# A change to a kernel

A Trainium2 kernel in raw Bass. Each change is traced through the code before it is run; then its result is given, and at the end why.

## The inputs

The reference program's inputs, by name, type and shape:

~~~text
L0_attn_x: float32 [8, 512, 128]
L0_attn_Wq: float32 [128, 1024]
L0_attn_bq: float32 [1024]
L0_attn_Wk: float32 [128, 64]
L0_attn_bk: float32 [64]
L0_attn_Wv: float32 [128, 64]
L0_attn_bv: float32 [64]
L0_attn_Wo: float32 [1024, 128]
L0_attn_bo: float32 [128]
L0_ffn_gate_w: float32 [128, 8]
L0_ffn_gate_b: float32 [8]
L0_ffn_w1: float32 [8, 128, 128]
L0_ffn_b1: float32 [8, 128]
L0_ffn_w2: float32 [8, 128, 128]
L0_ffn_b2: float32 [8, 128]
L0_ffn_w3: float32 [8, 128, 128]
L0_ffn_b3: float32 [8, 128]
~~~

## The kernel

This version passes the check below. Parts that the changes do not touch are left out, as marked.

~~~python
from contextlib import ExitStack
import concourse.bass as bass
from concourse import mybir
F32 = mybir.dt.float32
F32R = mybir.dt.float32r
ALU = mybir.AluOpType
ACT = mybir.ActivationFunctionType
AX = mybir.AxisListType
P = 128
EPS = 1e-5
def wait(engine, semaphore, value):
    if isinstance(value, int) and value <= 0:
        return
    engine.wait_ge(semaphore, value)
def at(start, count=1):
    return slice(start, start + count) if isinstance(start, int) else bass.ds(start, count)
def macaron_kernel(nc, x, Wq, bq, Wk, bk, Wv, bv, Wo, bo, gate_w, gate_b, w1, b1, w2, b2, w3, b3, out):
    B, S, D = x.shape
    E = gate_w.shape[1]
    DK = Wk.shape[1]
    H = Wq.shape[1] // DK
    TPB = S // P
    NT = B * TPB
    NCH = H * DK // P
    SLOT = 32
    GROUPS = B // TPB
    QUADS = H // TPB
# ... lines 28 to 30 left out
    NQ = B * QUADS
# ... lines 32 to 34 left out
    with ExitStack() as ctx:
# ... lines 36 to 50 left out
        R_B1, R_B2, R_B3, R_BQ, R_BO, R_BK, ROWS = 0, E, 2 * E, 3 * E, 3 * E + NCH, 3 * E + NCH + 1, 3 * E + NCH + 2
        bcol = sb("bcol", [P, ROWS])
        nb1 = sb("nb1", [P, E])
        nb3 = sb("nb3", [P, E])
# ... lines 55 to 57 left out
        stats = sb("stats", [P, NT, 6])
# ... lines 59 to 73 left out
        US = sb("sum_picksT", [P, 2, PAIRS, 2, S])
        picksT = US[:, 0, :, :, :].rearrange("p c h s -> p (c h s)").rearrange("p (u b t) -> p u b t", u=2, b=B)
        t1 = xn[:, :, :, :].rearrange("p u j d -> p u (j d)")
        t2 = sb("t2", [P, 2, S])
        VB = t2[:, 1, :].rearrange("p (j d) -> p j d", j=TPB)
        wraw = [picksT[:, 0, :, :].rearrange("p b t -> p (b t)"), picksT[:, 1, :, :].rearrange("p b t -> p (b t)"),
# ... lines 80 to 87 left out
        R = sb("R", [P, 3 * E, S], F32R)
        QH = [R[:, r:r + PAIRS, :] for r in (0, PAIRS, 14, 16)]
        QL = [R[:, r:r + PAIRS, :] for r in (2 * PAIRS, 3 * PAIRS, 18, 20)]
        XA = R[:, 2 * TPB:2 * TPB + 2, :]
        KH = R[:, 2 * TPB + 2:2 * TPB + 4, :]
# ... lines 93 to 102 left out
        OT = sb("OT_xnT", [P, NCH, S])
# ... lines 104 to 123 left out
        MR = sb("MR", [P, 2, PAIRS, S], F32R)
        xh = R[:, 0:E, :]
        xl = R[:, E:2 * E, :]
# ... lines 127 to 129 left out
        h2h, h2l = (R[:, 2 * E + 2 * k:2 * E + 2 * k + 2, :] for k in range(2, 4))
# ... lines 131 to 141 left out
        s_wl = sem("weights_low")
# ... lines 143 to 145 left out
        s_gb = sem("gate_bias_loaded")
# ... lines 147 to 150 left out
        s_bc = sem("bias_columns")
        s_nb = sem("negated_b1_b3")
        s_stats = sem("token_stats")
# ... lines 154 to 156 left out
        def ffn_sems(f):
            names = ("xn_done", "xn_transposed", "xnT_ready", "logits_done", "lgs_rows", "largest", "gate_exp", "sum_inverted",
                     "probs_ready", "probs_transposed", "probs_taken", "wtk_ready", "picks_transposed", "wT_ready",
                     "ind_taken", "wsum_done", "wd_written", "l1_done", "l2_done", "l3_done", "relu2_done", "l3_drained",
# ... lines 161 to 163 left out
        F = [ffn_sems(0), ffn_sems(1)]
        s_wb = [sem(f"wb_loaded{e}") for e in range(E)]
        s_choice = sem("gate_chain")
        s_b2m, s_b2 = sem("W2_b1_product"), sem("b2_shifted")
# ... lines 168 to 187 left out
        def ring_table():
            uses, drained_by = {}, []
            def use(name, *drains):
                assert name not in uses
                uses[name] = len(drained_by)
                drained_by.append(drains)
# ... lines 194 to 200 left out
        use0, slot0, wait_drained0 = ring_table()
        use, slot, wait_drained = ring_table()
# ... lines 203 to 234 left out
        def full_steps(g):
            b, i = g // QUADS, g % QUADS
            steps = ["q", "q2"] if g % 2 == 0 and g + 2 < NQ else []
# ... lines 238 to 250 left out
            return len([step for step in full_steps(g) if step not in ("turn", "weigh", "gate1")]) > 0
# ... lines 252 to 278 left out
        for g in range(1, NQ):
# ... lines 280 to 282 left out
            for what in full_steps(g):
# ... lines 284 to 293 left out
                elif what == "first_turns":
                    use("first_turns", (F[1]["x_low"], 2))
# ... lines 296 to 304 left out
        TAIL = {0: [("reciprocals", NQ - 1), ("turn", 2), ("normal", 3)],
                1: [("turn", 3), ("normal", 4)],
                2: [("scale", NQ - 1), ("turn", 4), ("normal", 5)],
                3: [("out", B - 1), ("turn", 5), ("logits", 4), ("normal", 6)],
                4: [("turn", 6), ("logits", 5)],
                5: [("moments", 8), ("logits", 6), ("root", 8)],
                6: [("invert", 8), ("normal", 7)],
                7: [("turn", 7)],
                8: [("logits", 7), ("largest", 1), ("exp", 1)],
                9: [("invert_sum", 1), ("probs", 1)],
                10: [("turn_probs", 1), ("choose", 0)],
# ... lines 316 to 334 stand in the diff
            else:
                steps = []
# ... lines 337 to 345 stand in the diff
            return b + 1 if f else b + 1 - TPB
        UNIT_USES = {"layer1": lambda f, u: [(F[f]["h1_ready"], u + 1)], "layer2": lambda f, u: [(F[f]["relu2_done"], 2 * u + 2)],
                     "layer3": lambda f, u: [(F[f]["l3_drained"], u + 1)], "sums": lambda f, g: [(s_sz, NQ)],
                     "turn": lambda f, b: [(F[f]["x_high"], b + 1)],
                     "logits": lambda f, b: [(F[f]["lgs_rows"], rows_count(f, b))],
# ... lines 351 to 363 stand in the diff
                use0((kind, arg), *UNIT_USES[kind](0, arg))
        for kind, arg in unit_steps(1):
            if kind in UNIT_USES:
                use(("late", kind, arg), *UNIT_USES[kind](1, arg))
        def unit_pair(f, kind, arg):
            return ring[slot(("late", kind, arg)) if f else slot0((kind, arg))]
        def wait_unit(engine, f, kind, arg):
            if f:
                wait_drained(engine, ("late", kind, arg))
            else:
                wait_drained0(engine, (kind, arg))
        def expert_pair(f, layer, u):
# ... lines 376 to 381 stand in the diff
                 slice(NT // 2, NT - TPB), slice(NT - TPB, NT)]
        BY_POOL = ((1, 2, 3, 4), (1, 4))
        def by_dve(f):
            return [b for b in range(B) if b not in BY_POOL[f]]
        def copied(f, b):
            return len(BY_POOL[0]) * f + BY_POOL[f].index(b) + 1
        @block.sync
        def _(sp):
            def load_x(b):
                sp.dma_start(xs[:, TPB * b:TPB * (b + 1), :], x[b].rearrange("(p j) d -> p j d", p=P)).then_inc(s_x[b], 16)
            def load_split(k):
                src = Wq if k == 3 else (w1, w2, w3)[k].rearrange("e d o -> d e o")
                dst = wraw[k] if k == 3 else wraw[k].rearrange("p (e o) -> p e o", e=E)
# ... lines 395 to 404 left out
            for b in range(TPB, B):
# ... lines 406 to 416 left out
            def send_weights(f, g, turned):
                s = F[f]
                sp.wait_ge(s["wT_ready"], g + 1)
# ... lines 420 to 450 left out
            def place_max_row(g):
                wait(sp, s_mt, g + 2)
# ... lines 453 to 455 left out
            def spread_sums(g):
                wait(sp, s_sz, g + 1)
                wait(sp, s_rc, g)
# ... lines 459 to 461 left out
            def send_reciprocals(g):
                wait(sp, s_rc, g + 1)
                sp.dma_start(rzd[g % 2].rearrange("u c (q r) -> (u c q) r", q=16), rc).then_inc(s_rzd, 16)
                wait(sp, s_rzd, 16 * (g + 1))
                wait(sp, s_sc, g - 1)
# ... lines 467 to 469 left out
            def attention():
                sp.wait_ge(s_wl, 4)
# ... lines 472 to 492 left out
            sp.wait_ge(s_out, 16 * B)
        @block.gpsimd
        def _(pool):
# ... lines 496 to 499 left out
            def add_exp(g, c):
                for t in range(1, TPB):
                    pool.wait_ge(s_exp, UNITS * g + TPB * c + t + 1)
                    if t == 1:
                        wait(pool, s_sf, g - 1)
# ... lines 505 to 508 left out
                    pool.tensor_tensor(US[:, g % 2, c, :, :], first, PU[:, TPB * c + t, :, :], ALU.add).then_inc(s_ua, 1)
            def xa_low(b):
                pool.wait_ge(s_xtd, b + 1)
                pool.wait_ge(s_xah, b + 1)
                pool.tensor_tensor(XA[:, 1, :], xaT, XA[:, 0, :].bitcast(F32), ALU.subtract).then_inc(s_xal, 1)
            def q_rest(g):
                for c in range(PAIRS):
                    pool.wait_ge(s_qc, PAIRS * g + c + 1)
                    pool.wait_ge(s_qh, PAIRS * g + c + 1)
                    pool.tensor_tensor(QL[g % len(QL)][:, c, :], q_whole(g)[:, c, :], QH[g % len(QH)][:, c, :].bitcast(F32), ALU.subtract
                                       ).then_inc(s_ql, 1)
            def add_bias(b):
# ... lines 521 to 524 left out
                pool.tensor_tensor(xb, xb, wTs[:, :].unsqueeze(1).to_broadcast([P, TPB, D]), ALU.add).then_inc(s_xb, 1)
            def weight_low(k):
# ... lines 527 to 529 left out
                pool.tensor_tensor(lo, wraw[k], hi.bitcast(F32), ALU.subtract).then_inc(s_wl, 1)
            def x_low(f, b):
                s = F[f]
                pool.wait_ge(s["x_high"], b + 1)
                pool.tensor_tensor(xl[:, b, :], xnT(f, b), xh[:, b, :].bitcast(F32), ALU.subtract).then_inc(s["x_low"], 1)
            def minus_ones():
                pool.memset(NEG[:, :].bitcast(F32), 0.0).then_inc(s_neg, 1)
                for par in range(2):
                    pool.wait_ge(s_neg, par + 1)
                    pool.memset(NEG[DK * par:DK * par + 1, :].bitcast(F32), -1.0).then_inc(s_neg, 1)
# ... lines 540 to 549 stand in the diff
                split2(0, 0)
            def split2(f, u):
                s, (high, low) = F[f], h2_of(u)
                for k in range(1 if u >= NU - 2 else 2):
                    pool.wait_ge(s["h2_high"], 2 * u + k + 1)
                    pool.tensor_tensor(low[:, k, :], t2[:, k, :], high[:, k, :].bitcast(F32), ALU.subtract
                                       ).then_inc(s["h2_ready"], 1)
            def units(f):
                for stage, arg in unit_steps(f):
                    if stage == "layer2":
                        split2(f, arg)
                    elif stage == "turn":
                        x_low(f, arg)
            def add_update(f, b):
                pool.wait_ge(s_uc, copied(f, b))
                xb = xs[:, TPB * b:TPB * (b + 1), :].rearrange("p j d -> p (j d)")
                pool.tensor_tensor(xb, xb, wb1[:, b - 1, :], ALU.add).then_inc(s_u, 1)
# ... lines 567 to 590 left out
        def _(pe):
            def warm(bank, count):
                for _ in range(count):
                    pe.transpose(bank[:, 0:P], ident[:, :], ident[:, :])
# ... lines 595 to 597 left out
            pe.transpose(head_pair("rows")[:, 0, 0:ROWS], brow[:, :], ident[0:ROWS, 0:ROWS]).then_inc(s_bt, 1)
            def product(pair, layer, e, high, low, low_ready=None):
# ... lines 600 to 603 left out
                for k in range(2):
                    if low_ready is not None:
                        pe.wait_ge(*low_ready(k))
                    mm = pe.matmul(pair[:, k, :], whi[:, layer, e, :], low[:, k, :], start=False, stop=True)
                return mm
            def layer1(f, u):
                s, p, e = F[f], u // E, u % E
                pe.wait_ge(s["x_low"], 2 * (p + 1))
                pe.wait_ge(s_wl, 1)
                wait_unit(pe, f, "layer1", u)
                product(expert_pair(f, 1, u), 0, e, xh[:, 2 * p:2 * p + 2, :], xl[:, 2 * p:2 * p + 2, :]).then_inc(s["l1_done"], 1)
            def layer2(f, u):
                s = F[f]
                pe.wait_ge(s["h1_high"], u + 1)
                pe.wait_ge(s_wl, 2)
                wait_unit(pe, f, "layer2", u)
                pair, e = expert_pair(f, 2, u), u % E
                for k in range(2):
# ... lines 622 to 624 left out
                    pe.matmul(pair[:, k, :], whi[:, 1, e, :], h1l[u % 2][:, k, :], start=False, stop=True).then_inc(s["l2_done"], 1)
            def layer3(f, u):
# ... lines 627 to 630 left out
                pe.wait_ge(s["h2_high"], 2 * u + 2)
                pe.wait_ge(s_wl, 3)
                wait_unit(pe, f, "layer3", u)
                if u == NU - 2:
                    product(expert_pair(f, 3, u), 2, u % E, h2h, h2l, lambda k: (s["h2_tail"], 1) if k else (s["h2_ready"], 2 * u + 1)
                            ).then_inc(s["l3_done"], 1)
                    return
                product(expert_pair(f, 3, u), 2, u % E, h2h, h2l, lambda k: (s["h2_ready"], 2 * u + k + 1)).then_inc(s["l3_done"], 1)
            def last_layer3(f, u):
# ... lines 640 to 643 left out
                for k in range(2):
                    pe.wait_ge(s["h2_high"], 2 * u + k + 1)
# ... lines 646 to 649 left out
                    else:
                        pe.wait_ge(s["h2_ready"], 2 * (NU - 1))
                    pe.matmul(pair[:, k, :], whi[:, 2, e, :], low[:, k, :], start=False, stop=True).then_inc(s["l3_done"], 1)
# ... lines 653 to 656 left out
            def logits(f, b, bank):
# ... lines 658 to 660 left out
            def turn_probs(f, g, bank):
# ... lines 662 to 664 left out
            def turn_weights(f, g, bank):
                s = F[f]
                pe.wait_ge(s["wtk_ready"], g + 1)
                pe.transpose(bank, wtk[:, g, :, :].rearrange("p e t -> p (e t)"), ident[:, :]).then_inc(s["picks_transposed"], 1)
            def turn_indicators(bank):
                for g in range(GROUPS):
                    mm = pe.transpose(bank[:, P * g:P * (g + 1)], ind[:, TPB * TPB * g:TPB * TPB * (g + 1), :].rearrange("p t e -> p (t e)"),
                                      ident[:, :])
                return mm
            def head():
                warm(turned_bank(2), 8)
                for b in range(TPB):
                    if b % 2 == 0:
                        wait_drained0(pe, ("turns", b))
                    turn_x(0, b, turned_bank(b))
                pe.wait_ge(s_gb, 16 * (1 + TPB))
# ... lines 681 to 699 stand in the diff
                    mm = pe.transpose(bank[:, P * k:P * (k + 1)], columns(k), ident[:, :])
                return mm
            def early_gate(g, n):
                s = F[1]
                wait_drained(pe, ("gate", g, n))
                for kind, b in EARLY[g, n]:
                    bank = early_bank(g, n, kind)
                    if kind == "logits":
# ... lines 708 to 712 left out
                    elif kind == "probs":
                        pe.wait_ge(s["probs_ready"], 1)
                        turn(bank, lambda k: GW[1][0]["prs"][:, P * k:P * (k + 1)]).then_inc(s["probs_transposed"], 1)
                    else:
                        turn_weights(1, 0, bank[:, 0:P])
# ... lines 718 to 721 left out
                    pe.wait_ge(s["xn_done"], b + 1)
                    turn(ring[slot("first_turns")][:, b, :], lambda k: xn[:, b, k, :]).then_inc(s["xn_transposed"], 1)
            def units(f):
                s = F[f]
                for stage, arg in unit_steps(f):
                    if stage == "layer1":
                        layer1(f, arg)
                    elif stage == "layer2":
# ... lines 730 to 735 stand in the diff
                        if stage == "sums":
                            sums(arg, bank)
                        elif stage == "turn":
                            turn_x(f, arg, bank)
                        elif stage == "logits":
                            logits(f, arg, bank)
                        elif stage == "out":
                            out_proj(arg, bank)
                        elif stage == "turn_probs":
                            turn_probs(f, arg, bank)
                        elif stage == "picks":
                            turn_weights(f, arg, bank[:, 0:P])
# ... lines 748 to 750 left out
            def update(f):
                s = F[f]
                warm(expert_pair(f, 2, NU - 1)[:, 0, :], 14 if f else 10)
# ... lines 754 to 756 left out
                for b in range(B - 2 if f == 0 else B):
                    apply_update(f, b)
            def apply_update(f, b):
# ... lines 760 to 767 left out
                rows = slice(SLOT * (b % TPB), SLOT * (b % TPB + 1))
                pe.matmul(bank[:, :], indT[rows, b // TPB, :], VB[rows].rearrange("p j d -> p (j d)"), start=True, stop=True,
                          tile_position=(rows.start, 0)).then_inc(s["update_done"], 1)
            def x_turn(b, bank):
                pe.wait_ge(s_axn, b + 1)
                for j in range(TPB):
                    mm = pe.transpose(bank[:, P * j:P * (j + 1)], xn[:, 0, j, :], ident[:, :])
                mm.then_inc(s_xt, 1)
# ... lines 776 to 778 left out
            def v_proj(b, bank):
                for j in range(TPB):
                    mm = pe.matmul(bank[:, DK * j:DK * (j + 1)], xaT[:, P * j:P * (j + 1)], wvs[:, :], start=True, stop=True)
                mm.then_inc(s_vf, 1)
# ... lines 783 to 794 left out
            def scores_for_max(g, u):
# ... lines 796 to 802 left out
                for par in range(2):
                    rows = slice(DK * par, DK * (par + 1))
                    mm = pe.matmul(banks[:, par, :], QH[g % len(QH)][rows, c, P * j:P * (j + 1)], KH[rows, g // QUADS % 2, :],
                                   start=True, stop=True)
                mm.then_inc(s_s, 1)
            def scores(g, u):
# ... lines 809 to 831 left out
                for par, rows in both:
                    mm = pe.matmul(banks[:, par, :], less[rows, :], MR[rows, g % 2, c, :], start=False, stop=True)
                mm.then_inc(s_st, 1)
            def sums(g, bank):
                pe.wait_ge(s_ua, (TPB - 1) * PAIRS * (g + 1))
                for par in range(2):
                    for c in range(PAIRS):
                        row = SLOT * (PAIRS * par + c)
                        mm = pe.matmul(bank[row:row + SLOT, :], ones[:, 0:SLOT], US[:, g % 2, c, par, :], start=True, stop=True,
                                       tile_position=(0, row))
                mm.then_inc(s_sf, 1)
# ... lines 843 to 853 left out
            def weigh(g, c, t):
# ... lines 855 to 857 left out
                for row in range(0, P, SLOT):
                    par, d = row // DK, row % DK
                    mm = pe.matmul(weigh_bank(g, c)[row:row + SLOT, :], Vn[:, g // QUADS % 2, t, d:d + SLOT],
                                   PU[:, TPB * c + t, par, :], start=(t == 0), stop=(t == TPB - 1), tile_position=(0, row))
                mm.then_inc(s_pv, 1)
            def out_proj(b, bank):
# ... lines 864 to 866 left out
                for j in range(TPB):
                    tokens = slice(P * j, P * (j + 1))
                    for c in range(NCH):
                        mm = pe.matmul(bank[:, tokens], OT[:, c, tokens], wos[:, c, :], start=(c == 0), stop=(c == NCH - 1))
                mm.then_inc(s_op, 1)
            def attention():
# ... lines 873 to 879 left out
                pe.wait_ge(s_wl, 4)
                pe.wait_ge(s_uc, copied(0, 3))
                for what, g, u in first_order():
# ... lines 883 to 897 left out
                    else:
# ... lines 899 to 903 left out
                        elif (g, u) == (0, 2):
                            pe.wait_ge(F[0]["x_updated"], by_dve(0).index(B - 1) + 1)
# ... lines 906 to 909 left out
                for g in range(1, NQ):
# ... lines 911 to 916 left out
                    for step in full_steps(g):
                        if step == "q":
                            q_proj(g + 2)
                        elif step == "q2":
                            q_proj(g + 3)
                            if i == 2 and b + 1 < B:
# ... lines 923 to 947 left out
                                k_proj(b + 1, misc_bank(g, "k"))
                            if turns_x(g):
                                x_turn(b + 1, misc_bank(g, "x_turn"))
            head()
            units(0)
            update(0)
            attention()
            units(1)
# ... lines 956 to 961 stand in the diff
                if u == NU - 1:
                    for k in range(2):
                        act.wait_ge(s["l2_done"], 2 * u + k + 1)
                        if k:
                            act.wait_ge(s["h2_tail"], 1)
                        else:
                            act.wait_ge(s["h2_ready"], 2 * (u - 1) + 1)
                        act.activation(t2[:, k, :], expert_pair(f, 2, u)[:, k, :], ACT.Relu, bias=bcol[:, e:e + 1]
                                       ).then_inc(s["relu2_done"], 1)
                        act.wait_ge(s["relu2_done"], 2 * u + k + 1)
# ... lines 972 to 984 stand in the diff
            def exp_again():
                act.activation(gst[:, 1, 3:4], epsb[:, 0:1], ACT.Exp, scale=-1.0)
            def root(k):
                act.wait_ge(s_var, k + 1)
                act.activation(std[:, PARTS[k]], mv[:, PARTS[k], 1], ACT.Sqrt, bias=epsb[:, 0:1]).then_inc(s_std, 1)
            def take_x(f, b, bank):
                s = F[f]
                act.wait_ge(s["xn_transposed"], b + 1)
                act.copy(xnT(f, b), bank).then_inc(s["xnT_ready"], 1)
                act.copy(xh[:, b, :], bank).then_inc(s["x_high"], 1)
            def scaled_probs(f, g):
                s, prs = F[f], GW[f][g]["prs"]
                act.wait_ge(s["sum_inverted"], g + 1)
                act.activation(prs, prs, ACT.Identity, scale=gst[:, g, 2:3]).then_inc(s["probs_ready"], 1)
            def head():
                s = F[0]
                for r, a in ((R_B1, b1), (R_B2, b2), (R_B3, b3), (R_BQ, bq.rearrange("(c p) -> c p", p=P)),
                             (R_BO, bo.rearrange("(c p) -> c p", p=P))):
                    act.dma_start(brow[r:r + a.shape[0], :], a).then_inc(s_rows, 16)
                for c in range(2):
                    act.dma_start(brow[R_BK:R_BK + 1, DK * c:DK * (c + 1)], bk.rearrange("(c p) -> c p", p=DK)).then_inc(s_rows, 16)
                root(0)
# ... lines 1007 to 1016 stand in the diff
                def x_high(b):
# ... lines 1018 to 1041 stand in the diff
                act.activation(GW[f][b // TPB]["lgs"][rows, :], bank[rows, :], ACT.Identity, bias=gbc[rows, 0:1]).then_inc(s["lgs_rows"], 1)
            def gate_exp(f, g):
                s = F[f]
                act.wait_ge(s["largest"], g + 1)
                act.activation(GW[f][g]["prs"], GW[f][g]["lgs"], ACT.Exp, bias=gst[:, g, 0:1], accum_out=gst[:, g, 1:2]
                               ).then_inc(s["gate_exp"], 1)
            def attention_normal(b):
                act.wait_ge(s_nmr, 2 if b == 0 else 3 if b < 3 else 4)
                wait(act, s_xt, b)
                if b == B - 1:
                    act.wait_ge(s_et, TPB - 1)
                normal(b, s_axn, 0)
            def normal(b, done, home=None):
                for j in range(TPB):
                    t = TPB * b + j
                    ins = act.activation(xn[:, b % 2 if home is None else home, j, :], xs[:, t, :], ACT.Identity, bias=nmr[:, t:t + 1], scale=rstd[:, t:t + 1])
                ins.then_inc(done, 1)
            def early_normal(b):
                act.wait_ge(s_nmr, 5)
                if b < 2:
                    act.wait_ge(s_vf, B - 1)
                else:
                    act.wait_ge(s_et, b - 1)
                normal(b, s_en)
            def first_normals():
                act.wait_ge(s_vf, B)
                act.wait_ge(s_nmr, 5)
                for b in range(2):
                    normal(b, F[1]["xn_done"])
            def early_gate(g, n):
                s = F[1]
                for kind, b in EARLY.get((g, n), []):
                    bank = early_bank(g, n, kind)
                    if kind == "logits":
                        logit_rows(1, b, bank)
                    elif kind == "turn":
                        act.wait_ge(s_et, b + 1)
                        act.copy(exT, bank).then_inc(s_ex, 1)
                    elif kind == "picks":
                        act.wait_ge(s["picks_transposed"], 1)
                        act.wait_ge(s_xb, B)
                        act.copy(GW[1][0]["wT"], bank[:, 0:P]).then_inc(s["wT_ready"], 1)
            def units(f):
                s = F[f]
                moments_of = {2: 5, 3: 5, 7: 7} if f else {b: 1 for b in range(TPB, B)}
                for stage, arg in unit_steps(f):
# ... lines 1088 to 1091 left out
                    elif stage == "normal":
                        act.wait_ge(s_nmr, moments_of.get(arg, 6))
                        wait(act, s["xn_transposed"], arg - 1)
                        normal(arg, s["xn_done"])
                    elif stage == "turn":
                        if f:
                            act.wait_ge(s_sf, NQ)
                            if arg >= TPB + 2:
                                act.wait_ge(s["x_low"], arg - TPB + 1)
# ... lines 1101 to 1109 left out
                    elif stage == "picks":
                        bank = unit_pair(f, stage, arg)[:, 0, :]
                        act.wait_ge(s["picks_transposed"], 3)
                        act.copy(GW[f][1]["wT"], bank[:, 0:P]).then_inc(s["wT_ready"], 1)
                        act.copy(indT.rearrange("p g t -> p (g t)"), bank[:, P:3 * P]).then_inc(s["ind_taken"], 1)
            def x_turned(b, bank):
                act.wait_ge(s_xt, b + 1)
                act.copy(xaT, bank).then_inc(s_xtd, 1)
                act.copy(XA[:, 0, :], bank).then_inc(s_xah, 1)
            def k_high(b, bank):
                act.wait_ge(s_kf, b + 1)
                act.activation(KH[:, b % 2, :], bank, ACT.Identity, bias=bcol[:, R_BK:R_BK + 1]).then_inc(s_kh, 1)
# ... lines 1122 to 1132 left out
            def exponent(g, u):
# ... lines 1134 to 1141 left out
                act.activation(PU[:, u, :, :], ring[slot(("scores", g, u))][:, :, :], ACT.Exp, scale=SCALE).then_inc(s_exp, 1)
            def take_sums(g, bank):
                act.wait_ge(s_sf, g + 1)
                wait(act, s_zc, 16 * HPQ * g)
                act.copy(SZ[:, :], bank).then_inc(s_sz, 1)
            def take_pair(g, c):
                act.wait_ge(s_pv, UNITS * g + TPB * (c + 1))
                wait(act, s_sc, g - 1)
                act.copy(OZ[:, g % 2, c, :], weigh_bank(g, c)).then_inc(s_oz, 1)
            def copy_update(f, b):
                act.wait_ge(F[f]["update_done"], b + 1)
                act.copy(wb1[:, b - 1, :], update_banks[b % len(update_banks)][:, :]).then_inc(s_uc, 1)
            def attention():
                act.activation(gst[:, 1, 3:4], epsb[:, 0:1], ACT.Sqrt)
                copy_update(0, 1)
                act.activation(NEG4, ones[:, :], ACT.Identity, scale=-1.0).then_inc(s_neg4, 1)
# ... lines 1158 to 1170 left out
                for g in range(NQ):
# ... lines 1172 to 1184 left out
                    if g == NQ - 1:
                        for b2 in range(2):
                            act.wait_ge(F[1]["xn_transposed"], b2 + 1)
                            act.copy(xh[:, b2, :], ring[slot("first_turns")][:, b2, :]).then_inc(F[1]["x_high"], 1)
# ... lines 1189 to 1222 left out
        def _(dve):
            for t in (gws, gbc, vacc):
                ins = dve.memset(t[tuple(slice(None) for _ in t.shape)], 0.0)
            ins.then_inc(s_zero, 1)
# ... lines 1227 to 1231 left out
            def ln_link(ins):
                ln_count[0] += 1
                ins.then_inc(s_ln, 1)
                dve.wait_ge(s_ln, ln_count[0])
            def tile_stats(b):
                for j in range(TPB):
                    ins = dve.bn_stats(stats[:, at(TPB * b + j), :].rearrange("p o k -> p (o k)"),
                                       xs[:, at(TPB * b + j), :].rearrange("p o d -> p (o d)"))
                return ins
            def moments(k):
                for t in range(PARTS[k].start, PARTS[k].stop):
                    ins = dve.bn_aggr(mv[:, t, :], stats[:, t, :])
                ins.then_inc(s_var, 1)
            def split1_high(f, u):
                s, e = F[f], u % E
                dve.wait_ge(s["l1_done"], u + 1)
                wait(dve, s["l2_done"], 2 * (u - 1))
                dve.tensor_scalar(h1h[u % 2], expert_pair(f, 1, u)[:, :, :], nb1[:, e:e + 1], None, ALU.max).then_inc(s["h1_high"], 1)
            def split1_low(f, u):
                s, e = F[f], u % E
                z = expert_pair(f, 1, u)[:, :, :]
                dve.wait_ge(s["h1_high"], u + 1)
                dve.scalar_tensor_tensor(out=h1l[u % 2], in0=z, scalar=nb1[:, e:e + 1], in1=h1h[u % 2].bitcast(F32), op0=ALU.max,
                                         op1=ALU.subtract).then_inc(s["h1_ready"], 1)
            def split1(f, u):
                split1_high(f, u)
                split1_low(f, u)
            def split2_second(f, u):
                s, (high, low) = F[f], h2_of(u)
                dve.wait_ge(s["h2_high"], 2 * u + 2)
                dve.tensor_tensor(low[:, 1, :], t2[:, 1, :], high[:, 1, :].bitcast(F32), ALU.subtract).then_inc(s["h2_tail"], 1)
            def invert(k):
# ... lines 1264 to 1277 left out
            def head():
                s = F[0]
                for half in range(2):
                    for b in (2 * half, 2 * half + 1):
                        ins = stats_of(b)
                    ins.then_inc(s_stats, 1)
                    dve.wait_ge(s_stats, half + 1)
                    moments(half)
                for b in range(TPB):
                    if b % 2 == 0:
                        invert(b // 2)
                    wait(dve, s["xn_transposed"], b - 1)
                    for j in range(TPB):
                        t = TPB * b + j
                        ins = dve.tensor_scalar(xn[:, b % 2, j, :], xs[:, t, :], mean[:, t:t + 1], rstd[:, t:t + 1],
                                                ALU.subtract, ALU.mult)
# ... lines 1294 to 1317 stand in the diff
            def reduce3(f, u):
                s, p, e = F[f], u // E, u % E
                dve.wait_ge(s_wb[e], 16 * (B // 2 * f + p + 1))
                if u == NU - 1:
                    for k in range(2):
                        dve.wait_ge(s["l3_done"], u + k + 1)
                        z = expert_pair(f, 3, u)[:, k, :]
                        dve.scalar_tensor_tensor(out=z, in0=z, scalar=nb3[:, e:e + 1], in1=PU[:, e, k, :], op0=ALU.max,
                                                 op1=ALU.mult, accum_out=vacc[:, e, p + k:p + k + 1]).then_inc(s["l3_drained"], 1)
                    return
                dve.wait_ge(s["l3_done"], u + 1)
                z = expert_pair(f, 3, u)[:, :, :]
                dve.scalar_tensor_tensor(out=z, in0=z, scalar=nb3[:, e:e + 1], in1=PU[:, e, :, :], op0=ALU.max,
                                         op1=ALU.mult, accum_out=vacc[:, e, p:p + 1]).then_inc(s["l3_drained"], 1)
            chain = [0]
            def choice_link(ins):
                chain[0] += 1
                ins.then_inc(s_choice, 1)
                dve.wait_ge(s_choice, chain[0])
            def largest(f, g):
                s = F[f]
                dve.wait_ge(s["lgs_rows"], rows_count(f, TPB * g + TPB - 1))
                dve.tensor_reduce(gst[:, g, 0:1], GW[f][g]["lgs"], AX.X, ALU.max, negate=True).then_inc(s["largest"], 1)
            def inverted_sum(f, g):
                s = F[f]
                dve.wait_ge(s["gate_exp"], g + 1)
                dve.reciprocal(gst[:, g, 2:3], gst[:, g, 1:2]).then_inc(s["sum_inverted"], 1)
            def choose_first(f, banks):
# ... lines 1346 to 1352 left out
                choice_link(dve.scalar_tensor_tensor(out=tb, in0=oh1, scalar=-2.0, in1=pt, op0=ALU.mult, op1=ALU.add))
# ... lines 1354 to 1368 left out
            def choose_late(f, part, bank):
# ... lines 1370 to 1376 left out
                elif part == 1:
                    first_of_equals(ta, oh1)
                    choice_link(dve.scalar_tensor_tensor(out=tb, in0=oh1, scalar=-2.0, in1=pt, op0=ALU.mult, op1=ALU.add))
                elif part == 2:
                    largest_prob(tb, ta)
                else:
                    first_of_equals(ta, tb)
                    choice_link(dve.tensor_tensor(by_batch(ind[:, t, :]), by_column(oh1), by_column(tb), ALU.add))
                    dve.tensor_tensor(by_expert(wtk[:, 1, :, :]), by_batch(ind[:, t, :]), by_column(pt), ALU.mult).then_inc(s["wtk_ready"], 1)
            def units(f):
                s = F[f]
                for stage, arg in unit_steps(f):
                    if stage == "split":
                        if arg == 0:
                            dve.wait_ge(s["wd_written"], 16)
                        split1(f, arg)
# ... lines 1393 to 1399 stand in the diff
                    elif stage == "scale":
                        scale(arg)
                    elif stage == "out":
                        add_y(arg, unit_pair(f, stage, arg)[:, 0, :])
                        dve.wait_ge(s_ya, B)
                        tile_stats(arg).then_inc(s_stats, 1)
                    elif stage == "moments":
                        dve.wait_ge(s_stats, 9 if f else 3)
                        moments(arg)
                    elif stage == "invert":
                        invert(arg)
                    elif stage == "largest":
                        largest(f, arg)
                    elif stage == "invert_sum":
                        inverted_sum(f, arg)
                    elif stage == "choose":
                        choose_late(f, arg, unit_pair(f, "turn_probs", 1)[:, 0, :])
                    elif stage == "picks":
                        dve.wait_ge(s["picks_transposed"], 4)
                        dve.tensor_reduce(wsum[:, :], unit_pair(f, stage, arg)[:, 1, 0:NT * E].rearrange("p (g e t) -> p e g t", g=GROUPS, e=E),
                                          AX.XY, ALU.add).then_inc(s["wsum_done"], 1)
                        dve.wait_ge(s["wsum_done"], 1)
                        dve.scalar_tensor_tensor(out=hv[:, :], in0=bcol[:, R_B3:R_B3 + E], scalar=0.5, in1=wsum[:, :], op0=ALU.mult,
                                                 op1=ALU.mult).then_inc(s["hv_ready"], 1)
            def update(f):
                s = F[f]
                dve.wait_ge(s["l3_drained"], NU + 1)
                dve.tensor_reduce(vv[:, :], vacc[:, :, :], AX.X, ALU.add).then_inc(s["v_chain"], 1)
# ... lines 1428 to 1430 left out
                dve.scalar_tensor_tensor(out=vrep, in0=vv[:, :].unsqueeze(1).to_broadcast(tiles), scalar=0.5,
                                         in1=hv[:, :].unsqueeze(1).to_broadcast(tiles), op0=ALU.mult, op1=ALU.add).then_inc(s["v_ready"], 1)
# ... lines 1433 to 1439 left out
            def add_update(f, b):
                dve.wait_ge(F[f]["update_done"], b + 1)
                xb = xs[:, TPB * b:TPB * (b + 1), :].rearrange("p j d -> p (j d)")
                dve.tensor_tensor(xb, xb, update_banks[b % len(update_banks)][:, :], ALU.add).then_inc(F[f]["x_updated"], 1)
            def k_low(b, bank):
                dve.wait_ge(s_kh, b + 1)
                dve.scalar_tensor_tensor(out=KL[:, b % 2, :], in0=bank, scalar=bcol[:, R_BK:R_BK + 1],
                                         in1=KH[:, b % 2, :].bitcast(F32), op0=ALU.add, op1=ALU.subtract).then_inc(s_kl, 1)
            def v_bias(b, bank):
                dve.wait_ge(s_vf, b + 1)
                dve.tensor_tensor(Vn[:, b % 2], bank[:, 0:TPB * DK].rearrange("p (j d) -> p j d", j=TPB),
                                  bvb[:, :].unsqueeze(1).to_broadcast([P, TPB, DK]), ALU.add).then_inc(s_v, 1)
# ... lines 1452 to 1467 left out
            def max_turned(g, bank):
                dve.wait_ge(s_mf, g + 2)
                wait(dve, s_mrow, 32 * (g - 1))
                dve.tensor_copy(mT[0:2 * UNITS, :], bank[0:2 * UNITS, 0:P]).then_inc(s_mt, 1)
            def reciprocals(g):
                dve.wait_ge(s_zc, 16 * HPQ * (g + 1))
                wait(dve, s_rzd, 16 * g)
                dve.reciprocal(rc, zc).then_inc(s_rc, 1)
            def scale(g):
# ... lines 1477 to 1479 left out
                if i == 0:
                    wait(dve, s_op, g // QUADS)
                dve.tensor_tensor(OT[:, PAIRS * i:PAIRS * (i + 1), :], OZ[:, g % 2, :, :], rzb[:, g % 2, :, :], ALU.mult
                                  ).then_inc(s_sc, 1)
            def add_y(b, bank):
# ... lines 1485 to 1487 left out
                dve.tensor_tensor(xb, xb, bank.rearrange("p (j d) -> p j d", j=TPB), ALU.add).then_inc(s_ya, 1)
            def stats_of_y(b):
                dve.wait_ge(s_ya, b + 1)
                ins = tile_stats(b)
                if b in (TPB - 1, B - 2):
                    ins.then_inc(s_stats, 1)
            def attention():
                dve.wait_ge(F[0]["x_updated"], 1)
                tile_stats(0).then_inc(s_stats, 1)
                dve.wait_ge(s_stats, 4)
# ... lines 1498 to 1509 left out
                updated_stats(2).then_inc(s_stats, 1)
                dve.wait_ge(s_stats, 5)
# ... lines 1512 to 1522 left out
                for g in range(NQ):
# ... lines 1524 to 1540 left out
                    if g == 1:
                        for b2 in range(TPB - 1, B):
                            ins = updated_stats(b2)
                        ins.then_inc(s_stats, 1)
                    elif g == 3:
                        invert(5)
                    elif g == 2:
                        dve.wait_ge(s_stats, 6)
# ... lines 1549 to 1553 left out
                    if g == NQ - 1:
                        for b2 in range(2):
                            dve.wait_ge(F[1]["x_high"], b2 + 1)
                            dve.tensor_tensor(xl[:, b2, :], ring[slot("first_turns")][:, b2, :], xh[:, b2, :].bitcast(F32),
                                              ALU.subtract).then_inc(F[1]["x_low"], 1)
                    if g >= 2 and whole_array(g):
                        scale(g - 2)
                    if g == MOMENTS4:
                        dve.wait_ge(s_stats, 7)
# ... lines 1563 to 1565 left out
                    elif g == NQ - 1:
                        dve.wait_ge(s_stats, 8)
# ... lines 1568 to 1587 left out
def kernel(**inputs):
# ... lines 1589 to 1594 left out
    for name in _INS:
        a = _np.ascontiguousarray(inputs[name])
        arrays[f"in_{name}"] = a
        args.append(nc.dram_tensor(f"in_{name}", a.shape, _mybir.dt.from_np(a.dtype), kind="ExternalInput").ap())
    shape = inputs["L0_attn_x"].shape
    args.append(nc.dram_tensor("out_0", shape, _mybir.dt.float32, kind="ExternalOutput").ap())
# ... lines 1601 to 1603 left out
~~~

## The check

Each version is built for the chip and then run in the instruction-level simulator with its race detector on. The run must end, and the outputs must be finite and agree with the reference within bounds. A version can fail by a data race, a semaphore race, a deadlock, NaN or inf, wrong values, a read of memory that it has not written, or a refusal by the build. The simulator fills memory that was never written with NaN and refuses most reads of bytes that still belong to an earlier tile.

## Change 1, to the kernel above

~~~diff
--- before.py
+++ after.py
@@ -316,19 +316,21 @@
                 11: [("choose", 1), ("choose", 2)],
                 12: [("choose", 3)],
                 13: [("picks", 1)]}
-        GATE1 = {0: [("moments", 2), ("root", 2)],
-                 1: [("invert", 2), ("normal", 4)],
-                 2: [("turn", 4), ("normal", 5)],
-                 3: [("turn", 5), ("logits", 4), ("normal", 6)],
-                 4: [("turn", 6), ("logits", 5), ("normal", 7)],
-                 5: [("turn", 7), ("logits", 6)],
-                 6: [("logits", 7), ("largest", 1), ("exp", 1)],
-                 7: [("invert_sum", 1), ("probs", 1)],
-                 8: [("turn_probs", 1), ("choose", 0)],
-                 9: [("choose", 1)],
-                 10: [("choose", 2)],
-                 11: [("choose", 3)],
-                 12: [("picks", 1)]}
+        GATE1 = {0: [("stats", 4)],
+                 1: [("stats", 5), ("stats", 6)],
+                 2: [("stats", 7), ("moments", 2), ("root", 2)],
+                 3: [("invert", 2), ("normal", 4)],
+                 4: [("turn", 4), ("normal", 5)],
+                 5: [("turn", 5), ("logits", 4), ("normal", 6)],
+                 6: [("turn", 6), ("logits", 5), ("normal", 7)],
+                 7: [("turn", 7), ("logits", 6)],
+                 8: [("logits", 7), ("largest", 1), ("exp", 1)],
+                 9: [("invert_sum", 1), ("probs", 1)],
+                 10: [("turn_probs", 1), ("choose", 0)],
+                 11: [("choose", 1)],
+                 12: [("choose", 2)],
+                 13: [("choose", 3)],
+                 14: [("picks", 1)]}
         def unit_steps(f):
             if f:
                 steps = [("layer1", 0), ("split", 0), ("sums", NQ - 1), ("normal", 2), ("layer1", 1), ("split", 1), ("layer2", 0)]
@@ -337,9 +339,15 @@
             for u in range(NU):
                 if u + 2 < NU:
                     steps += [("layer1", u + 2), ("split", u + 2)]
+                if f == 0 and u == 0:
+                    steps.append(("first_weights", 0))
+                if f == 0 and u == 1:
+                    steps.append(("reduce", 0))
                 if u + 1 < NU:
                     steps.append(("layer2", u + 1))
                 steps.append(("layer3", u))
+                if f or u:
+                    steps.append(("reduce", u))
                 steps += (TAIL if f else GATE1).get(u, [])
             return steps
         def rows_count(f, b):
@@ -351,13 +359,13 @@
                      "out": lambda f, b: [(s_ya, B)],
                      "turn_probs": lambda f, g: [(F[f]["probs_taken"], 1)],
                      "picks": lambda f, g: [(F[f]["wT_ready"], 2), (F[f]["ind_taken"], 1), (F[f]["wsum_done"], 1)]}
-        use0("rows", (s_bc, 1), (s_b2, 1))
-        for b in range(0, TPB, 2):
-            use0(("turns", b), (F[0]["x_high"], b + 2))
-        use0("logits", (F[0]["gate_exp"], 1))
+        use0("rows", (s_bc, 1))
+        use0(("turns", 0), (F[0]["x_high"], 2), (F[0]["x_low"], 2))
+        use0(("turns", 2), (F[0]["x_high"], TPB))
+        use0("logits", (F[0]["gate_exp"], 1), (s_b2, 1))
         use0(("layer1", 0), (F[0]["h1_ready"], 1))
+        use0(("turn_probs", 0), (F[0]["wT_ready"], 1))
         use0(("layer1", 1), (F[0]["h1_ready"], 2))
-        use0(("turn_probs", 0), (F[0]["wT_ready"], 1))
         use0(("layer2", 0), (F[0]["relu2_done"], 2))
         for kind, arg in unit_steps(0):
             if kind in UNIT_USES:
@@ -376,6 +384,7 @@
             return unit_pair(f, f"layer{layer}", u)
         def head_pair(name):
             return ring[slot0(name)]
+        b2_bank = head_pair("logits")[:, 1, E:2 * E]
         def turned_bank(b):
             return head_pair(("turns", b - b % 2))[:, b % 2, :]
         PARTS = [slice(0, 2 * TPB), slice(2 * TPB, NT // 2), slice(NT // 2, NT), slice(0, TPB), slice(TPB, 3 * TPB), slice(3 * TPB, NT), slice(0, NT // 2),
@@ -540,10 +549,9 @@
                 pool.wait_ge(s_neg, 3)
             def head():
                 pool.wait_ge(F[0]["xn_done"], TPB)
-                x_low(0, 0)
-                x_low(0, 1)
                 weight_low(0)
                 weight_low(1)
+                pool.wait_ge(F[0]["x_low"], 2)
                 x_low(0, 2)
                 x_low(0, 3)
                 weight_low(2)
@@ -681,19 +689,17 @@
                 wait_drained0(pe, "logits")
                 for b in range(TPB):
                     logits(0, b, head_pair("logits")[:, 0, :])
+                layer1(0, 0)
                 pe.wait_ge(s_w[1], 16)
                 pe.wait_ge(s_bc, 1)
+                pe.wait_ge(F[0]["largest"], 1)
                 for e in range(E):
-                    mm = pe.matmul(head_pair("rows")[:, 1, e:e + 1], wraw[1][:, P * e:P * (e + 1)], bcol[:, R_B1 + e:R_B1 + e + 1],
+                    mm = pe.matmul(b2_bank[:, e:e + 1], wraw[1][:, P * e:P * (e + 1)], bcol[:, R_B1 + e:R_B1 + e + 1],
                                    start=True, stop=True)
                 mm.then_inc(s_b2m, 1)
-                layer1(0, 0)
                 wait_drained0(pe, ("turn_probs", 0))
                 turn_probs(0, 0, head_pair(("turn_probs", 0))[:, 0, :])
                 layer1(0, 1)
-                wait_drained0(pe, ("layer2", 0))
-                warm(head_pair(("layer2", 0))[:, 0, :], 20)
-                turn_weights(0, 0, head_pair(("turn_probs", 0))[:, 1, 3 * P:4 * P])
                 layer2(0, 0)
             def turn(bank, columns):
                 for k in range(TPB):
@@ -730,6 +736,8 @@
                         layer2(f, arg)
                     elif stage == "layer3":
                         layer3(f, arg)
+                    elif stage == "first_weights":
+                        turn_weights(f, 0, head_pair(("turn_probs", 0))[:, 1, 3 * P:4 * P])
                     elif stage in UNIT_USES:
                         wait_unit(pe, f, stage, arg)
                         bank, other = (unit_pair(f, stage, arg)[:, k, :] for k in range(2))
@@ -956,6 +964,16 @@
             update(1)
         @block.scalar
         def _(act):
+            def relu2_half(f, u, k):
+                s = F[f]
+                e = R_B2 + u % E
+                act.wait_ge(s["l2_done"], 2 * u + k + 1)
+                wait(act, s["h2_ready"], 2 * (u - 1) + k + 1)
+                act.activation(t2[:, k, :], expert_pair(f, 2, u)[:, k, :], ACT.Relu, bias=bcol[:, e:e + 1]
+                               ).then_inc(s["relu2_done"], 1)
+                wait(act, s["l3_done"], u)
+                act.wait_ge(s["relu2_done"], 2 * u + k + 1)
+                act.copy(h2h[:, k, :], t2[:, k, :]).then_inc(s["h2_high"], 1)
             def relu2(f, u):
                 s = F[f]
                 e = R_B2 + u % E
@@ -972,13 +990,7 @@
                         act.copy(h2_of(u)[0][:, k, :], t2[:, k, :]).then_inc(s["h2_high"], 1)
                     return
                 for k in range(2):
-                    act.wait_ge(s["l2_done"], 2 * u + k + 1)
-                    wait(act, s["h2_ready"], 2 * (u - 1) + k + 1)
-                    act.activation(t2[:, k, :], expert_pair(f, 2, u)[:, k, :], ACT.Relu, bias=bcol[:, e:e + 1]
-                                   ).then_inc(s["relu2_done"], 1)
-                    wait(act, s["l3_done"], u)
-                    act.wait_ge(s["relu2_done"], 2 * u + k + 1)
-                    act.copy(h2h[:, k, :], t2[:, k, :]).then_inc(s["h2_high"], 1)
+                    relu2_half(f, u, k)
             def weight_high(k):
                 act.wait_ge(s_w[k], 16)
                 act.copy(wqhi[:, :] if k == 3 else whi[:, k, :, :].rearrange("p e o -> p (e o)"), wraw[k]).then_inc(s_wh, 1)
@@ -1007,10 +1019,8 @@
                 act.wait_ge(s_bt, 1)
                 act.copy(bcol[:, :], head_pair("rows")[:, 0, 0:ROWS]).then_inc(s_bc, 1)
                 root(1)
+                weight_high(0)
                 exp_again()
-                act.wait_ge(s_bc, 1)
-                act.activation(nb1[:, :], bcol[:, R_B1:R_B1 + E], ACT.Identity, scale=-1.0).then_inc(s_nb, 1)
-                act.activation(nb3[:, :], bcol[:, R_B3:R_B3 + E], ACT.Identity, scale=-1.0).then_inc(s_nb, 1)
                 def x_turned(b):
                     act.wait_ge(s["xn_transposed"], b + 1)
                     act.copy(xnT(0, b), turned_bank(b)).then_inc(s["xnT_ready"], 1)
@@ -1018,24 +1028,27 @@
                     act.copy(xh[:, b, :], turned_bank(b)).then_inc(s["x_high"], 1)
                 x_turned(0)
                 x_turned(1)
+                x_turned(2)
                 x_high(0)
-                x_turned(2)
+                x_turned(3)
                 x_high(1)
-                x_turned(3)
-                weight_high(0)
+                act.wait_ge(s_bc, 1)
+                act.activation(nb1[:, :], bcol[:, R_B1:R_B1 + E], ACT.Identity, scale=-1.0).then_inc(s_nb, 1)
+                act.activation(nb3[:, :], bcol[:, R_B3:R_B3 + E], ACT.Identity, scale=-1.0).then_inc(s_nb, 1)
+                weight_high(1)
                 x_high(2)
-                x_high(3)
-                weight_high(1)
                 act.wait_ge(s["largest"], 1)
                 act.activation(GW[0][0]["prs"], head_pair("logits")[:, 0, :], ACT.Exp, bias=gst[:, 0, 0:1], accum_out=gst[:, 0, 1:2]
                                ).then_inc(s["gate_exp"], 1)
+                x_high(3)
                 scaled_probs(0, 0)
                 weight_high(2)
+                act.wait_ge(s_b2, 1)
+                act.wait_ge(s_wl, 3)
+                relu2_half(0, 0, 0)
                 act.wait_ge(s["picks_transposed"], 1)
                 act.copy(GW[0][0]["wT"], head_pair(("turn_probs", 0))[:, 1, 3 * P:4 * P]).then_inc(s["wT_ready"], 1)
-                act.wait_ge(s_b2, 1)
-                act.wait_ge(s_wl, 3)
-                relu2(0, 0)
+                relu2_half(0, 0, 1)
             def logit_rows(f, b, bank):
                 s, rows = F[f], slice(SLOT * (b % TPB), SLOT * (b % TPB + 1))
                 act.wait_ge(s["logits_done"], b + 1)
@@ -1294,24 +1307,24 @@
                     ins.then_inc(s["xn_done"], 1)
                 dve.wait_ge(s_id, 1)
                 dve.tensor_reduce(mask[:, :], ident[:, :].rearrange("p (b j e) -> p j b e", b=TPB, j=TPB), AX.XY, ALU.add).then_inc(s_mask, 1)
+                for b in range(2):
+                    dve.wait_ge(s["x_high"], b + 1)
+                    dve.tensor_tensor(xl[:, b, :], turned_bank(b), xh[:, b, :].bitcast(F32), ALU.subtract).then_inc(s["x_low"], 1)
                 dve.wait_ge(s["logits_done"], TPB)
                 dve.wait_ge(s_gb, 16 * (1 + TPB))
                 logit, peak = head_pair("logits")[:, 0, :], head_pair("logits")[:, 1, 0:1]
                 choice_link(dve.tensor_reduce(peak, logit, AX.X, ALU.max))
                 choice_link(dve.tensor_scalar(peak, peak, gbc[:, 0:1], -1.0, ALU.add, ALU.mult))
                 dve.tensor_scalar(gst[:, 0, 0:1], peak, gbc[:, 0:1], None, ALU.add).then_inc(s["largest"], 1)
-                stats_of(TPB)
+                dve.wait_ge(s_nb, 2)
+                split1_high(0, 0)
                 inverted_sum(0, 0)
+                split1_low(0, 0)
                 dve.wait_ge(s_b2m, 1)
-                dve.tensor_tensor(bcol[:, R_B2:R_B2 + E], bcol[:, R_B2:R_B2 + E], head_pair("rows")[:, 1, 0:E], ALU.add
+                dve.tensor_tensor(bcol[:, R_B2:R_B2 + E], bcol[:, R_B2:R_B2 + E], b2_bank, ALU.add
                                   ).then_inc(s_b2, 1)
                 choose_first(0, head_pair(("turn_probs", 0)))
-                dve.wait_ge(s_nb, 2)
-                split1(0, 0)
                 split1(0, 1)
-                for b in range(TPB + 1, B - 1):
-                    stats_of(b)
-                stats_of(B - 1).then_inc(s_stats, 1)
             def stats_of(b):
                 dve.wait_ge(s_x[b], 16)
                 return tile_stats(b)
@@ -1393,7 +1406,12 @@
                     elif stage == "layer3":
                         if arg >= NU - 2:
                             split2_second(f, arg)
+                    elif stage == "reduce":
                         reduce3(f, arg)
+                    elif stage == "stats":
+                        ins = stats_of(arg)
+                        if arg == B - 1:
+                            ins.then_inc(s_stats, 1)
                     elif stage == "reciprocals":
                         scale(arg - 1)
                         reciprocals(arg)
~~~

### Trace

**Step 1. Hunks.**
- GATE1 gains "stats" 4 to 7 at u=0..2; the rest shifts by two, picks at u=14 (`s_stats`, ring order).
- `unit_steps`: new "first_weights" (u=0) and "reduce" steps; for f=0, reduce 0 moves into u=1.
- `use0` table: drains change (`s_b2` moves from "rows" to "logits", `x_low` 2 added to turns 0); turn_probs 0 and layer1 1 swap.
- `b2_bank` is bank 1 of the logits pair, columns E:2E.
- Pool head drops x_low 0 and 1, and waits `x_low >= 2`.
- PE head: layer1(0,0) earlier, waits `largest`, writes `b2_bank`; warm and its drain wait removed; `turn_weights` moves to units.
- PE units: "first_weights".
- ACT: `relu2_half` factored out; head reordered (`s_wh`, `s_nb`, `x_high`, `wT_ready`).
- DVE head: computes xl 0 and 1 from PSUM; split1 0 earlier; stats removed.
- DVE units: "reduce", "stats".

**Step 2. Sizes.** `SLOT * (b % TPB)` with SLOT=32 and "normal" up to 7 give TPB=4, B=8. `xh = R[:, 0:E]` is indexed by b and p=u//E runs to B//2, so E=8, NU=32. Picks at u=14 lies inside the loop.

**Step 3. DVE reads `turned_bank(b)` while ACT reads the pair?** `turned_bank(b)` is bank b%2 of pair ("turns", 0). ACT's order is x_turned 0, 1, 2, x_high(0), x_turned 3, x_high(1). DVE waits `x_high >= 1` before bank 0; both ACT reads of bank 0 precede or are that copy. For b=1 it waits for 2, raised by the last ACT read of bank 1. The Trainium skill, "PSUM — Partial Sum Buffer", states that ScalarE's queue is strict FIFO and that two engines on one bank collide, reads included. While DVE reads bank 0, ACT touches only bank 1 or pair ("turns", 2). The transposes are ordered through ACT's `xn_transposed` waits. One PSUM input and one SBUF input is legal on DVE. The next user of the slot waits `(F[0]["x_low"], 2)`, newly added.

**Step 4. `x_low` counts.** DVE raises 1, 2. Pool waits `x_low >= 2` before raising 3, 4, so value 2 can only be met by DVE. `layer1(0,0)` needs `2*(p+1)=2`; p=1 needs 4. The totals are unchanged.

**Step 5. Bank 1 of the logits pair.** DVE writes and reads `peak` at column 0 there. The last read carries `largest`=1, and PE waits `F[0]["largest"], 1` before its eight matmuls into columns 8..15. `start=True` clears bits, not data, and nothing accumulates. DVE reads `b2_bank` after `s_b2m >= 1`; all 8 columns are written. ACT's exp reads bank 0 only. For earlier slot users, if there are any, `wait_drained0(pe, "logits")` is still ahead. The next user waits on `gate_exp` and `s_b2`, both listed now. "rows" bank 1 is no longer used, so dropping `s_b2` there is consistent.

**Step 6. Cycle in the head?** DVE: x_low(1) needs x_high(1) on ACT, which needs x_turned(3), needing xn_done 4, earlier on DVE. `weight_high(0)` needs only a DMA. PE layer1(0,0) needs x_low 2 and `s_wl >= 1` (Pool, after xn_done 4). DVE then: largest, `s_nb`, split1_high (l1_done 1), inverted_sum (gate_exp, which needs largest and weight_high(1)), split1_low, `s_b2m` (PE, after largest). Every wait points backward.

**Step 7. Ring order.** Indices: rows 0, turns0 1, turns2 2, logits 3, layer1_0 4, turn_probs 5, layer1_1 6, layer2_0 7, then layer1_2 8, layer2_1 9, layer3_0 10. The ring size is left out; eight banks in pairs allow at most four, taken below. layer1_0 waits `s_bc`; turn_probs waits x_high 2, x_low 2; layer1_1 waits x_high 4 (ACT, right after the exp); layer2_0 waits gate_exp and `s_b2`; layer1_2 waits h1_ready 1. layer2_1 waits `wT_ready` 1, and "first_weights" precedes it on PE. `turn_weights` needs `wtk_ready` from `choose_first`, which needs only probs_transposed. ACT copies wT after `relu2_half(0,0,0)`, needing l2_done 1, `s_b2`, `s_wl >= 3`; Pool's weight_low(2) needs x_high 4 and weight_high(2), both earlier on ACT. layer3_0 needs h2_high 2 from `relu2_half(0,0,1)`, after the wT copy. No cycle forms. The removed `wait_drained0(pe, ("layer2", 0))` is repeated by `wait_unit(pe, f, "layer2", u)` inside `layer2`.

**Step 8. `turn_weights` target.** It writes bank 1 of the turn_probs pair after `wtk_ready`, the same wait as before the move; the body of `choose_first` is left out. The slot stays reserved until `wT_ready`.

**Step 9. relu2 halves.** `relu2_half` has the old waits with `e = R_B2 + u % E`. For u=0, k=0: l2_done 1, then relu2_done 1; k=1: l2_done 2, relu2_done 2. The waits on `s_b2` and `s_wl` still precede both.

**Step 10. `bcol` R_B2 update.** ACT's copy writes it (`s_bc`), PE waits `s_bc`, DVE waits `s_b2m`: ordered. `nb1`/`nb3` still follow `s_bc`; `s_nb >= 2` precedes split1_high.

**Step 11. Reduce steps.** For f=1 and u≥1, "reduce" follows "layer3" directly, the old DVE order. PE, ACT and Pool have no branch for it, and it is not in `UNIT_USES`. For f=0 the DVE order is split 2, stats 4, split 3, reduce 0, reduce 1; `l3_drained` still counts 1, 2 in order. split 2 needs l2_done 2 and l1_done 3, both early. layer1_3 (index 11) waits relu2_done 2. layer2_2 (12) waits h1_ready 3. layer3_1 (13) waits relu2_done 4. layer1_4 (14) waits l3_drained 1, raised by reduce 0, which precedes split 4 on DVE. reduce 0 needs `s_wb[0]`, sent after `wT_ready`, already traced. A three-slot ring would make layer3_1 wait l3_drained 1, and reduce 0 precedes reduce 1 there too. At u=31 `split2_second` then `reduce3` run as before.

**Step 12. Stats.** `s_stats` reaches 2 in the head, 3 at stats 7 (arg == B-1), and "moments" waits 3 immediately after. Tiles 16..31 are all written by stats 4..7 on the same FIFO queue, one increment on the last, the pattern `head` uses. Moments 2, root 2, invert 2, normal 4 keep their order. Later counts 4 and up are unaffected.

**Step 13. Delayed gate group 1.** Batches 4 and 5 are needed by layer1 at p=2, u=16, issued at loop u=14, needing x_low 6; turn 5 is at u=5. The loads overwrite `PU[:, e]`, and their waits sit in the left-out SP lines. Picks precede reduce 16 by two units, so the dependency points backward.

**Step 14. Weighing.** No printed wait forms a cycle, and every moved access has an ordering line. The riskiest new access is the PE write into `b2_bank`, which shares a bank with `peak`; `pe.wait_ge(F[0]["largest"], 1)` closes it, and `(s_b2, 1)` on "logits" guards reuse. The residual risk lies in the left-out ring and SP lines. The version is expected to pass.

Verdict before the run: it passes the check (chance of passing: 77 in 100).

### Result

The version passed the check. It also gave the right result on a Trainium2 chip.

## Why change 1 passed

A near version failed with a data race:

~~~text
PsumBankConflict: PSUM bank conflict (core 0): PE WRITE(ring0) and the earlier DVE WRITE(ring0) both use PSUM bank 1, partitions 0-31, and nothing orders them: the earlier instruction is DVE instruction #67 and engine PE is only synchronized with DVE instructions through #66.
Prior Instruction I-12289 : DVE TensorReduce wait:S[gate_bias_loaded]>=80 out=[dt.float32@ring0_set+512:[[1024, 128], [1, 1]]] in=[dt.float32@ring0_set:[[1024, 128], [1, 512]]] op=AluOpType.max axis=AxisListType.X  update:S[gate_chain]++1
[cut]
~~~

From that version to this one:

~~~diff
--- before.py
+++ after.py
@@ -693,4 +693,5 @@
                 pe.wait_ge(s_w[1], 16)
                 pe.wait_ge(s_bc, 1)
+                pe.wait_ge(F[0]["largest"], 1)
                 for e in range(E):
                     mm = pe.matmul(b2_bank[:, e:e + 1], wraw[1][:, P * e:P * (e + 1)], bcol[:, R_B1 + e:R_B1 + e + 1],
~~~

The rule comes from the Trainium skill, "PSUM — Partial Sum Buffer": two engines on one bank × 32-partition quadrant collide even at disjoint columns, so a semaphore must order them. The message applies the same rule.

The change puts `b2_bank = head_pair("logits")[:, 1, E:2 * E]` in the bank where DVE keeps `peak` at column 0. In the earlier kernel these matmuls wrote `head_pair("rows")[:, 1, ...]`, a different pair, so they never shared a bank with `peak`.

`pe.wait_ge(F[0]["largest"], 1)` keeps it right. `largest` is raised by the last of the three DVE instructions on `peak`, and `choice_link` chains the first two ahead of it.

The near version lacks that wait. Its prior instruction I-12289 is `dve.tensor_reduce(peak, logit, AX.X, ALU.max)`: it waits `gate_bias_loaded>=80`, which is 16·(1+4), writes `ring0_set+512`, bank 1, and raises `gate_chain`. It is DVE #67, and PE was ordered only through #66, likely the second `x_low` subtraction that `layer1(0, 0)` waits for. The PE instruction is cut from the message; it is likely the first `b2_bank` matmul. The waits on `s_w[1]` and `s_bc` are met by a load and by ACT's copy into `bcol`, and neither orders PE behind the DVE instructions on `peak`. No chip result is given for the near version (not run).

The trace in hindsight. Step 5 decided it: it named the bank shared by `peak` and `b2_bank` and the wait on `largest`, the line the near version lacks.

Steps 7 and 11 rested on a guessed ring of four slots. The message puts the logits pair, index 3 among the printed uses, in `ring0`, so the left-out slot mapping stays unconfirmed. Step 8 rested on the left-out `choose_first`, and step 13 on the left-out SP waits for `PU[:, e]`. The pass settles those doubts for the check: no deadlock and no race reported. The wait value 80 confirms TPB=4 from step 2.

To carry over. When a change moves a matmul output into spare columns of a PSUM bank that VectorE or ScalarE also uses, find the other engine's last access to that bank and check that PE is ordered behind it, as here by a wait on the semaphore that access raises; disjoint columns give no protection.
